# Final layer's residual output: order of units, residual loads in pieces, and a last unit handled in two halves

A Trainium2 kernel in raw Bass, reviewed for correctness before it was run.

## The reference

~~~python
import numpy as np
import jax
import jax.numpy as jnp
def _softmax(x, axis=-1):
    return jax.nn.softmax(x, axis=axis)
def _gelu(x):
    return jax.nn.gelu(x, approximate=True)
def _silu(x):
    return jax.nn.silu(x)
def _sigmoid(x):
    return jax.nn.sigmoid(x)
def _layernorm(x, axis=-1, eps=1e-05):
    m = jnp.mean(x, axis=axis, keepdims=True)
    v = jnp.var(x, axis=axis, keepdims=True)
    return (x - m) / jnp.sqrt(v + eps)
def _scatter_add(tgt, idx, src, axis=0):
    return tgt.at[idx].add(src)
def _segment_sum(src, seg, n):
    return jax.ops.segment_sum(src, seg, n)
kernel_name = 'mk_gnn_preln_d1_gnn_r32_9c816e'
def setup_inputs(seed: int=0):
    np.random.seed(seed)
    _w = jnp.asarray
    def _rec_inputs():
        import jax
        import jax.numpy as jnp
        _gk = jax.random.key(seed)
        x = -0.0003713 + 1 * jax.random.normal(jax.random.fold_in(_gk, 1), (3125, 128), jnp.float32)
        _s = jax.random.randint(jax.random.fold_in(_gk, 2), (50000,), 0, 3125, jnp.int32)
        _d = jax.random.randint(jax.random.fold_in(_gk, 3), (50000,), 0, 3125, jnp.int32)
        _loop = jnp.arange(3125, dtype=jnp.int32)
        src = jnp.concatenate([_s, _d, _loop])
        dst = jnp.concatenate([_d, _s, _loop])
        _o = jnp.argsort(dst, stable=True)
        src = src[_o]
        dst = dst[_o]
        edge_attr_16 = jax.random.uniform(jax.random.fold_in(_gk, 11), (103125, 16), jnp.float32, 0.0, 1)
        return (x, src, dst, edge_attr_16)
    x, src, dst, edge_attr_16 = _rec_inputs()
    def _L0_gnn_setup():
        import jax, jax.numpy as jnp
        import numpy as np
        N_NODES = 3125
        N_EDGES = 50000
        EMB = 128
        EDGE_F = 16
        BN_EPS = 1e-05
        def _gin_conv(x, src, dst, edge_attr, w1, b1, bn_w, bn_b, w2, b2, ew, eb):
            edge_emb = edge_attr @ ew.T + eb
            n = x.shape[0]
            agg_x = jax.ops.segment_sum(x[src], dst, num_segments=n) + x
            agg_e = jax.ops.segment_sum(edge_emb, dst, num_segments=n) + eb
            h = jnp.concatenate([agg_x, agg_e], axis=1)
            h = h @ w1.T + b1
            mean = jnp.mean(h, axis=0)
            var = jnp.mean((h - mean) ** 2, axis=0)
            h = (h - mean) * jax.lax.rsqrt(var + BN_EPS) * bn_w + bn_b
            h = jax.nn.relu(h)
            return h @ w2.T + b2
        key = jax.random.key(seed)
        ks = jax.random.split(key, 12)
        s = 0.05
        x = jax.random.normal(ks[0], (N_NODES, EMB), jnp.float32)
        edge_attr = jax.random.uniform(ks[1], (N_EDGES, EDGE_F), jnp.float32)
        edge_index = jax.random.randint(ks[2], (2, N_EDGES), 0, N_NODES, jnp.int32)
        W1 = jax.random.normal(ks[3], (5, 2 * EMB, 2 * EMB), jnp.float32) * s
        B1 = jax.random.normal(ks[4], (5, 2 * EMB), jnp.float32) * s
        BNW = jax.random.uniform(ks[5], (5, 2 * EMB), jnp.float32, 0.5, 1.5)
        BNB = jax.random.normal(ks[6], (5, 2 * EMB), jnp.float32) * s
        W2 = jax.random.normal(ks[7], (5, EMB, 2 * EMB), jnp.float32) * s
        B2 = jax.random.normal(ks[8], (5, EMB), jnp.float32) * s
        EW = jax.random.normal(ks[9], (5, EMB, EDGE_F), jnp.float32) * s
        EB = jax.random.normal(ks[10], (5, EMB), jnp.float32) * s
        return {'x': x, 'edge_attr': edge_attr, 'W1': W1, 'B1': B1, 'BNW': BNW, 'BNB': BNB, 'W2': W2, 'B2': B2, 'EW': EW, 'EB': EB, 'edge_index': edge_index}
    _L0_gnn_all = _L0_gnn_setup()
    _L0_gnn_in = {k: v for k, v in _L0_gnn_all.items() if k in ('W1', 'B1', 'BNW', 'BNB', 'W2', 'B2', 'EW', 'EB')}
    del _L0_gnn_all
    return {'x': x, 'src': src, 'dst': dst, 'edge_attr_16': edge_attr_16, 'L0_gnn_W1': _L0_gnn_in['W1'], 'L0_gnn_B1': _L0_gnn_in['B1'], 'L0_gnn_BNW': _L0_gnn_in['BNW'], 'L0_gnn_BNB': _L0_gnn_in['BNB'], 'L0_gnn_W2': _L0_gnn_in['W2'], 'L0_gnn_B2': _L0_gnn_in['B2'], 'L0_gnn_EW': _L0_gnn_in['EW'], 'L0_gnn_EB': _L0_gnn_in['EB']}
def reference(x, src, dst, edge_attr_16, L0_gnn_W1, L0_gnn_B1, L0_gnn_BNW, L0_gnn_BNB, L0_gnn_W2, L0_gnn_B2, L0_gnn_EW, L0_gnn_EB):
    import jax
    import jax.numpy as jnp
    def _L0_gnn_ref(x, edge_attr, W1, B1, BNW, BNB, W2, B2, EW, EB, edge_index):
        import jax, jax.numpy as jnp
        import numpy as np
        N_NODES = 3125
        N_EDGES = 50000
        EMB = 128
        EDGE_F = 16
        BN_EPS = 1e-05
        def _gin_conv(x, src, dst, edge_attr, w1, b1, bn_w, bn_b, w2, b2, ew, eb):
            edge_emb = edge_attr @ ew.T + eb
            n = x.shape[0]
            agg_x = jax.ops.segment_sum(x[src], dst, num_segments=n) + x
            agg_e = jax.ops.segment_sum(edge_emb, dst, num_segments=n) + eb
            h = jnp.concatenate([agg_x, agg_e], axis=1)
            h = h @ w1.T + b1
            mean = jnp.mean(h, axis=0)
            var = jnp.mean((h - mean) ** 2, axis=0)
            h = (h - mean) * jax.lax.rsqrt(var + BN_EPS) * bn_w + bn_b
            h = jax.nn.relu(h)
            return h @ w2.T + b2
        src, dst = (edge_index[0], edge_index[1])
        h = x
        for l in range(5):
            h = _gin_conv(h, src, dst, edge_attr, W1[l], B1[l], BNW[l], BNB[l], W2[l], B2[l], EW[l], EB[l])
            if l < 4:
                h = jax.nn.relu(h)
        return h
    edge_index = jnp.stack([src, dst])
    h = jnp.maximum(_layernorm(x, axis=-1), 0.0)
    x = x + _L0_gnn_ref(h, edge_attr_16, L0_gnn_W1, L0_gnn_B1, L0_gnn_BNW, L0_gnn_BNB, L0_gnn_W2, L0_gnn_B2, L0_gnn_EW, L0_gnn_EB, edge_index)
    return x
_drawn_inputs = setup_inputs
def setup_inputs(seed=0):
    import zlib
    import numpy as np
    out = dict(_drawn_inputs(seed))
    spreads = {}
    factors = {}
    for name, (base, spread) in spreads.items():
        noise = np.random.default_rng([zlib.crc32(name.encode()), seed]).standard_normal(out[name].shape)
        drawn = base * np.exp(spread * noise) if base else spread * noise
        out[name] = jnp.asarray(drawn.astype(out[name].dtype))
    for name, factor in factors.items():
        out[name] = (out[name] * factor).astype(out[name].dtype)
    return out
~~~

## The kernel before

This version passed the check below.

Parts that the change does not touch are left out, as marked.

~~~python
import concourse.bass as bass
from concourse import mybir
from contextlib import ExitStack
P = 128
N_NODES, D = 3125, 128
N_EDGES, EDGE_F = 103125, 16
HID = 2 * D
LAYERS = 5
EPS = 1e-5
NODE_TILES = -(-N_NODES // P)
LAST_ROWS = N_NODES - (NODE_TILES - 1) * P
REC = 1 + EDGE_F
GW = 3
SG = 6
SC = SG * GW
COLS = 25 * 7 * SC
STRIPS = COLS // SC
GROUPS = COLS // GW
CHUNKS = 7
CW = COLS // CHUNKS
CSTRIPS = CW // SC
WIN_G = P
WIN = 2 * P
STEP = 8
AW = NODE_TILES * GW
AP = AW + 1
SLOTS = 2
DST_SLOTS = 2
CNT_BANKS = 3
FIRSTS = -(-N_EDGES // WIN) - 1
LIN = (FIRSTS + 1) * WIN
PAIRS = LIN + WIN
FAR = 1 << 20
STRIPS0, GB = 10, 126
BLOCK0 = STRIPS0 * SG
BLOCKS = 1 + -(-(GROUPS - BLOCK0) // GB)
KEYG = BLOCK0 + (BLOCKS - 1) * GB
CHUNK_GROUPS = GROUPS // CHUNKS
OV = 2
KEYS = KEYG + OV * CHUNKS
ROW_TILES = 33
RUN = 11
TILES = ROW_TILES * NODE_TILES
STEPS = -(-(-(-N_EDGES // P)) // RUN)
DW = 40
LEAD = 6
ATTR_PARTS = ((0, 2), (2, 4), (4, 9), (9, 16), (16, 25))
DST_ROWS = (13, 12)
ORDER = -(-N_EDGES // P)
SELF_TILE = TILES
BATCH = 5
PAD_TILES = TILES + NODE_TILES
BATCHES = PAD_TILES // BATCH
UNITS = -(-NODE_TILES // 4)
UW = 4 * P
TERMS = 6
SK = TERMS * REC
PIECES = 2
UPPER = 64
LW = 504
WIDTHS = [min(LW, N_NODES - c * LW) for c in range(CHUNKS)]
WARM_START, WARM_TAIL = 45, 4
LATE = 4
HALVES = [(c, h) for c in range(LATE) for h in range(2)] + [(c, h) for h in range(2) for c in range(LATE, CHUNKS)]
EVICTED = 2 * LATE + 1
FIRST_UNITS = 4
ACT_RELUS, DVE_RELUS = 12, 2
LN_SCALE = 1024.0
TOP = 2.0 ** 14
ALU = mybir.AluOpType
ACT = mybir.ActivationFunctionType
F32, BF16, FP16, I32 = mybir.dt.float32, mybir.dt.bfloat16, mybir.dt.float16, mybir.dt.int32
AX = mybir.AxisListType
W1A, W2T, B1, BNW, BNB, B2 = 0, 256, 512, 514, 516, 518
WP_COLS = 646
W1B, EWB = 0, 256
MP_COLS = 256 + SK
PLUS1, S_A, S_B, M_A, M_B, EPSC, ZERO, LAST, STACK = 0, 1, 2, 3, 4, 5, 6, 7, 8
C_COLS = STACK + SK
ds = bass.ds
STAGE, DST_AT, TAB_AT, X_AT, ATTR_AT = 616, 1640, 1706, 1772, 2028
SUMS_AT, SQUARES_AT, SHIFT_AT, NORM_AT = 7, 20, 34, 36
BOUNDS_TILE = 14
PICK_AT, OV_KEYS_AT, CHECK_AT = 32, 45, 74
PAIR = 2
OV_AT = (56, 60, 74, 98, 124, 148, 170)
SPARE_ROWS, LO_AT = 6, 2250
# ... lines 88 to 131 left out
def gin_program(nc, x, first, dst_lin, pair_lin, order, dst_win, src, dst, attr, consts, wpack, mpack, out, rest_dram, starts, picks):
    assert COLS % CHUNKS == 0 and CW % SC == 0 and CHUNKS % 2 == 1 and UNITS % 2 == 1
    assert SG * AW <= 512 and PAD_TILES % BATCH == 0 and TILES * P >= N_EDGES and STEPS * RUN <= TILES
    with ExitStack() as whole:
        def sem(name):
            return whole.enter_context(nc.semaphore(name))
        def sb(ctx, name, shape, dt):
            return ctx.enter_context(nc.sbuf_tensor(name, shape, dt))
        banks = [whole.enter_context(nc.psum_tensor(f"bank{i}", [P, 512], F32)) for i in range(8)]
# ... lines 141 to 214 left out
        with ExitStack() as ctx:
# ... lines 216 to 381 left out
            with nc.Block() as block:
                @block.sync
                def _(sp):
# ... lines 385 to 404 left out
                    sp.dma_start(x_st[0:LAST_ROWS, NODE_TILES - 1, :],
                                 x[(NODE_TILES - 1) * P:N_NODES, :]).then_inc(s_x, 16)
                    for m in range(3, len(ATTR_PARTS)):
                        attr_rows(m)
# ... lines 409 to 427 left out
                    for c in range(CHUNKS):
# ... lines 429 to 431 left out
                        sp.dma_start(adj[UPPER:UPPER + LAST_ROWS, NODE_TILES - 1, c * CW:(c + 1) * CW],
                                     adj[0:LAST_ROWS, NODE_TILES - 1, c * CW:(c + 1) * CW]).then_inc(s_copy, 16)
                    sp.wait_ge(s_copy, 16 * CHUNKS)
                @block.gpsimd
                def _(pool):
                    nc.gpsimd.iota(thr[:, 0:1], [[0, 1]], base=0, channel_multiplier=GW,
                                   allow_small_or_imprecise_dtypes=True)
# ... lines 439 to 450 left out
                    nc.gpsimd.iota(iota_d, [[1, DW]], base=0, channel_multiplier=0,
                                   allow_small_or_imprecise_dtypes=True).then_inc(s_iota, 1)
                    pool.wait_ge(s_ident0, 1)
                    nc.gpsimd.affine_select(out=ident[:, :], in_=ident[:, :], compare_op=ALU.not_equal, fill=1.0,
                                            base=0, pattern=[[-1, P]], channel_multiplier=1).then_inc(s_ident, 1)
                    def rows(b):
                        pool.wait_ge(s_lidx, min(b, 2) + 1)
                        nc.gpsimd.indirect_dma_start(row_st(b), None, dst_lin.rearrange("(r w) -> r w", w=WIN),
                                                     bass.IndirectOffsetOnAxis(row_i[0:in_block(b), b:b + 1], 0)
                                                     ).then_inc(s_row[b], 16)
                    def pairs(b):
                        pool.wait_ge(s_start, b + 1)
                        nc.gpsimd.indirect_dma_start(pair_st(b), None, pair_lin,
                                                     bass.IndirectOffsetOnAxis(start_i[0:in_block(b), b:b + 1], 0)
                                                     ).then_inc(s_pair[b], 16)
                    def overflow_pairs():
                        pool.wait_ge(s_pick, 1)
                        for i in range(OV):
                            nc.gpsimd.indirect_dma_start(ov_pair[:, i * 2 * WIN_G:(i + 1) * 2 * WIN_G], None, pair_lin,
                                                         bass.IndirectOffsetOnAxis(pick_i[:, i:i + 1], 0)
                                                         ).then_inc(s_ovp[i], 16)
                    def low_piece(i):
                        pool.wait_ge(s_hi, i + 1)
                        nc.gpsimd.tensor_tensor(units(hp, i)[:, :, 1, :], units(x_st, i), units(hp, i)[:, :, 0, :],
                                                ALU.subtract).then_inc(hp_done, 1)
                    def add_overflow(c):
                        if c == 0:
                            pool.wait_ge(s_pcol, 16)
                        cols = [pool.value_load(ov_col[0:1, n:n + 1], min_val=c * CW, max_val=(c + 1) * CW - GW)
                                for n in range(c * OV, (c + 1) * OV)]
                        pool.wait_ge(s_ev, max(strip_at((c + 1) * CSTRIPS - 1), overflow_at(c)) + 1)
                        for i, col in enumerate(cols):
                            nc.gpsimd.tensor_tensor(adj[:, :, ds(col, GW)], adj[:, :, ds(col, GW)],
# ... lines 484 to 497 left out
                    for u in range(STRIPS):
                        if u == PICK_AT:
                            pool.wait_ge(s_step, 3 * SPARE_ROWS)
                            nc.gpsimd.iota(iota_g, [[1, CHUNK_GROUPS]], base=0, channel_multiplier=0,
                                           allow_small_or_imprecise_dtypes=True).then_inc(s_thr, 1)
# ... lines 503 to 508 left out
                        if u == CHECK_AT:
                            pool.wait_ge(s_order, 32)
                            pool.wait_ge(s_step, STEPS)
                            for h in range(2):
                                nc.gpsimd.tensor_tensor(moved[h], order_st(h)[:, 1:], order_st(h)[:, 0:ORDER // 2],
                                                        ALU.subtract).then_inc(s_moved, 1)
                    pool.wait_ge(s_ov, OV * CHUNKS)
                @block.vector
                def _(dve):
                    V = nc.vector
# ... lines 519 to 540 left out
                    def make_keys(pair, hi, rel, lo, a, firsts):
# ... lines 542 to 545 left out
                        V.scalar_tensor_tensor(lo, hi, -float(P // STEP), pair[:, :, 0], ALU.mult, ALU.add).then_inc(s_key, 1)
                        V.scalar_tensor_tensor(a, rel, float(GW), hi, ALU.min, ALU.add).then_inc(s_key, 1)
                    def keys(b):
                        dve.wait_ge(s_pair[b], 16)
# ... lines 550 to 571 left out
                    def overflow_keys():
                        for i in range(OV):
                            dve.wait_ge(s_ovp[i], 16)
                        make_keys(ov_pair.rearrange("p (e c) -> p e c", c=2), ov_hi, ov_rel, ov_lo, ov_a,
                                  [(slice(i * WIN_G, (i + 1) * WIN_G), pick_f[:, 1, i:i + 1]) for i in range(OV)])
                    def one_hots(n, g, tiles):
                        if n >= SLOTS:
                            dve.wait_ge(s_cnt, last_counted(n - SLOTS) + 1)
                        equal(lo_oh[n % SLOTS][:, 0:tiles * P], iota_lo, key_lo[:, g:g + tiles], P, tiles)
                        equal(a_oh[n % SLOTS][:, 0:tiles * AP], iota_a, key_a[:, g:g + tiles], AP, tiles).then_inc(s_oh, 1)
                    dve.wait_ge(s_first, 16)
                    dve.wait_ge(s_thr, 2)
# ... lines 584 to 609 left out
                    for u in range(STRIPS):
# ... lines 611 to 640 left out
                        if u == NORM_AT + 4 * UNITS + 1:
                            dve.wait_ge(s_hi, UNITS)
                            V.tensor_tensor(half_of(1), x_st[0:LAST_ROWS, NODE_TILES - 1, :], half_of(0),
                                            ALU.subtract).then_inc(hp_done, 1)
# ... lines 645 to 648 left out
                        if u == CHECK_AT + 24:
                            dve.wait_ge(s_all, 1)
                            V.tensor_scalar(flag[:, :], stack_ps[0:1, 0:1], 0.5, None, ALU.is_ge).then_inc(s_flag, 1)
                    dve.wait_ge(l_wp, 16)
                    w1 = wp[:, W1A:W1A + HID]
                    V.tensor_scalar(w1, w1, 1.0 / LN_SCALE, None, ALU.mult).then_inc(w1_scaled, 1)
                    dve.wait_ge(s_cnt, strip_at(STRIPS - 1) + 1)
                    bound_parts(V, steps, uw0, ab0, ub0)
# ... lines 657 to 662 left out
                def _(pe):
# ... lines 664 to 666 left out
                    def transposes(b):
# ... lines 668 to 678 left out
                        last.then_inc(s_tr, 1)
                    def counts(n, batch, first, tiles, own=None):
                        pe.wait_ge(s_oh, batch + 1)
                        if n >= CNT_BANKS:
# ... lines 683 to 730 left out
                    for u in range(STRIPS):
# ... lines 732 to 760 left out
                        for c, k in agg0_steps(u):
                            if k == 0:
                                pe.wait_ge(s_ov, OV * (c + 1))
                                pe.wait_ge(hp_done, UNITS)
                                if c >= 2:
                                    pe.wait_ge(s_agg0_ev, c - 1)
# ... lines 767 to 787 left out
                def _(act):
# ... lines 789 to 804 left out
                    def high_piece(i):
                        act.wait_ge(s_y, min(4 * i + 4, NODE_TILES))
                        nc.scalar.activation(units(hp, i)[:, :, 0, :], units(x_st, i), ACT.Copy).then_inc(s_hi, 1)
                    def chunk_out(c):
# ... lines 809 to 927 left out
            GCHAIN = 3
            with nc.If(general > 0):
                with nc.Block() as block:
                    @block.sync
                    def _(sp):
# ... lines 933 to 946 left out
                        last_rest = rest_dram[:, (NODE_TILES - 1) * COLS:NODE_TILES * COLS]
                        sp.dma_start(last_rest[UPPER:UPPER + LAST_ROWS, :], last_rest[0:LAST_ROWS, :]).then_inc(s_gcopy, 16)
                        sp.wait_ge(s_gcopy, 16)
                        sp.dma_start(adj[UPPER:UPPER + LAST_ROWS, NODE_TILES - 1, :],
                                     adj[0:LAST_ROWS, NODE_TILES - 1, :]).then_inc(s_gcopy, 16)
                        sp.wait_ge(s_gcopy, 32)
                        with sp.Fori(0, CHUNKS) as c:
# ... lines 954 to 956 left out
                    @block.gpsimd
                    def _(pool):
                        nc.gpsimd.memset(g_zero, 0.0)
                        nc.gpsimd.iota(g_first, [[GW, SG]], base=0, channel_multiplier=0,
# ... lines 961 to 964 left out
                    def _(dve):
                        V = nc.vector
                        dve.wait_ge(s_gset, 1)
                        with dve.Fori(0, STRIPS) as u:
                            with dve.Fori(0, BATCHES) as t:
# ... lines 970 to 989 left out
                                dve.wait_ge(s_gcnt, u * BATCHES + t + 1)
                            V.tensor_scalar(g_first, g_first, float(SC), None, ALU.add).then_inc(s_gnext, 1)
                            dve.wait_ge(s_gev, u + 1)
                            for g in range(SG):
# ... lines 994 to 1068 left out
        with ExitStack() as ctx:
# ... lines 1070 to 1072 left out
            row = sb(ctx, "bound_row", [P, 4, D], F32)
            ones = sb(ctx, "ones2", [P, P], F32)
            stats = sb(ctx, "bn_stats", [P, 2, CHUNKS * 6], F32)
            small = sb(ctx, "bn_small", [P, 28], F32)
            mv = small[:, 0:4].rearrange("p (h s) -> p h s", h=2)
            ab = small[:, 4:8]
            sd, rstd, scale, ub = (small[:, a:a + 2] for a in range(8, 16, 2))
            means, ms, shift = (small[:, a:a + 4].rearrange("p (h s) -> p h s", h=2) for a in range(16, 28, 4))
            x_res = hp_t[:, 0:2 * NODE_TILES * D].bitcast(F32).rearrange("p (k f) -> p k f", k=NODE_TILES)
            agg_ps, edge_ps, bound_ps = (banks[3], banks[0]), banks[1], banks[2]
            w2_ps = banks[0:FIRST_UNITS]
            w1_ps = [banks[4:6], banks[6:8]]
            def w1_bank(c, h):
                if (c, h) == (CHUNKS - 1, 1):
                    return w1_ps[0][0][:, P:P + WIDTHS[c]]
                return w1_ps[c % 2][h][:, 0:WIDTHS[c]]
            def columns(c):
                return slice(c * LW, c * LW + WIDTHS[c])
            l_x = sem("residual_loaded")
            rest_loaded = sem("count_rest_loaded")
            rest_free = sem("count_rest_buffer_free")
            ones_done = sem("ones_made")
            agg_done = sem("agg_done")
            agg_ev = sem("agg_evacuated")
            w1_done = sem("w1_done")
            h1_ev = sem("h1_evacuated")
            st_done = sem("bn_stats_done")
            mv_done = sem("bn_moments_done")
            sd_done = sem("bn_deviation_done")
            dve_relu_done = sem("dve_relu_done")
            bn_c = sem("bn_chain")
            bn_ready = sem("bn_ready")
            relu_done = sem("relu_done")
            w2_done = sem("w2_done")
            t_done = sem("bias_added")
            hi_done = sem("high_piece_done")
            xb_done = sem("residual_with_bias")
            o_done = sem("out_added")
            o_st = sem("out_stored")
            BN_STEPS = 8
            RELU_WAITS = (
                ((1, 0), (5, 0)),
                ((2, 0), (0, 1)),
                ((3, 0), (6, 0)),
                ((4, 0), (8, 0)),
                ((9, 2), (10, 0)),
                ((11, 0), (12, 0)),
                ((11, 0), (12, 0)),
            )
            WSTEPS = 16
            def tiles_of(u):
                return 1 if u == UNITS - 1 else 4
            def rows_of(u):
                return LAST_ROWS if u == UNITS - 1 else P
            def unit_view(half, u):
                k, r = tiles_of(u), rows_of(u)
                if u == UNITS - 1:
                    return tail[0:r, half * D:(half + 1) * D].rearrange("p (k f) -> p k f", k=k)
                return h1[0:r, half, u * UW:u * UW + k * P].rearrange("p (k f) -> p k f", k=k)
            def w2_view(u):
                k, r = tiles_of(u), rows_of(u)
                return w2_ps[u % FIRST_UNITS][0:r, 0:k * P].rearrange("p (k f) -> p k f", k=k)
            def hp_view(u, piece):
                k, r = tiles_of(u), rows_of(u)
                return hp[0:r, u * 4:u * 4 + k, piece, :]
            def sums_of(c):
                return h1[:, 1, columns(c)]
            def later(l):
                return not (isinstance(l, int) and l == 0)
            with nc.Block() as block:
                @block.sync
                def _(sp):
                    def load_layer(l):
                        sp.wait_ge(hp_done, (l + 1) * UNITS)
                        sp.dma_start(mp, mpack[ds(l, 1)].rearrange("a p c -> (a p) c")).then_inc(l_mp, 16)
                        sp.dma_start(wp[:, :], wpack[ds(l, 1)].rearrange("a p c -> (a p) c")).then_inc(l_wp, 16)
                        with sp.If(general > 0):
                            for c, w in enumerate(WIDTHS):
                                with sp.Fori(0, NODE_TILES) as k:
                                    sp.wait_ge(rest_free, ((l - 1) * CHUNKS + c) * NODE_TILES + k + 1)
                                    sp.dma_start(rest_view(c, w), rest_dram[:, ds(k * COLS + c * LW, w)]
                                                 ).then_inc(rest_loaded, 16)
                    with sp.Fori(1, LAYERS) as l:
                        load_layer(l)
                    sp.wait_ge(agg_done, (LAYERS - 1) * CHUNKS)
                    sp.dma_start(x_res[:, 0:NODE_TILES - 1, :],
                                 x[0:(NODE_TILES - 1) * P, :].rearrange("(k p) f -> p k f", p=P)).then_inc(l_x, 16)
                    sp.dma_start(x_res[0:LAST_ROWS, NODE_TILES - 1, :],
                                 x[(NODE_TILES - 1) * P:N_NODES, :]).then_inc(l_x, 16)
                    for u in range(UNITS):
                        sp.wait_ge(o_done, u + 1)
                        if u < UNITS - 1:
                            sp.dma_start(out[u * UW:(u + 1) * UW, :].rearrange("(k p) f -> p k f", p=P),
                                         unit_view(1, u)).then_inc(o_st, 16)
                        else:
                            sp.dma_start(out[u * UW:N_NODES, :], tail[0:LAST_ROWS, D:2 * D]).then_inc(o_st, 16)
                    sp.wait_ge(o_st, 16 * UNITS)
                @block.tensor
                def _(pe):
                    def aggregate(l, c, b):
                        n, w = (l - 1) * CHUNKS + c, WIDTHS[c]
                        if c < 2:
                            pe.wait_ge(t_done, (l - 1) * UNITS + FIRST_UNITS + c)
                        else:
                            pe.wait_ge(agg_ev, n - 1)
                        def products(k, stop):
                            for s in pieces_of(k):
                                last = nc.tensor.matmul(agg_ps[b][:, 0:w], hp[:, k, s, :], adj[:, k, c * LW:c * LW + w],
                                                        start=(k == 0 and s == 0), stop=stop and s == pieces_of(k)[-1])
                            return last
                        for k in range(NODE_TILES - 1):
                            if c == 0 and k % 4 == 0:
                                pe.wait_ge(hp_done, l * UNITS + k // 4 + 1)
                            products(k, False)
                        if c == 0:
                            pe.wait_ge(hp_done, (l + 1) * UNITS)
                        with pe.If(general > 0):
                            for k in range(NODE_TILES):
# ... lines 1191 to 1198 left out
                    def hidden(l, c, halves=(0, 1)):
# ... lines 1200 to 1202 left out
                        for h in halves:
                            if (c, h) == (CHUNKS - 1, 1):
                                pe.wait_ge(st_done, l * len(HALVES) + half_at(c, 0) + 1)
                            elif c >= 2:
                                pe.wait_ge(h1_ev, l * EVICTED + 2 * (c - 2) + h + 1)
                            nc.tensor.matmul(w1_bank(c, h), m6[:, h * P:(h + 1) * P], s6[:, columns(c)],
                                             start=True, stop=False)
                        if later(l):
                            pe.wait_ge(agg_ev, (l - 1) * CHUNKS + c + 1)
                        for h in halves:
                            nc.tensor.matmul(w1_bank(c, h), wp[:, W1A + h * P:W1A + (h + 1) * P], sums_of(c),
                                             start=False, stop=True).then_inc(w1_done, 1)
                    def late_halves(l):
                        for c in range(LATE, CHUNKS):
                            hidden(l, c, (1,))
                    def edge_weights(l):
                        pe.wait_ge(l_mp, (l + 1) * 16)
                        edge_weight_product(pe, edge_ps).then_inc(m_ps, 1)
                    def relus_wait(l, u, h):
                        act_n, dve_n = RELU_WAITS[u][h]
                        if act_n:
                            pe.wait_ge(relu_done, l * ACT_RELUS + act_n)
                        if dve_n:
                            pe.wait_ge(dve_relu_done, l * DVE_RELUS + dve_n)
                    def project(l, u, h):
                        relus_wait(l, u, h)
                        r = rows_of(u)
                        for j in range(tiles_of(u)):
                            a = u * UW + j * P
                            last = nc.tensor.matmul(w2_ps[u % FIRST_UNITS][0:r, j * P:(j + 1) * P], h1[:, h, a:a + r],
                                                    wp[:, W2T + h * P:W2T + (h + 1) * P], start=(h == 0 and j == 0),
                                                    stop=(h == 1), skip_group_check=True)
                        return last
                    def projections(l, final):
                        if not final:
                            pe.wait_ge(w2_scaled, l + 1)
                        for u in range(FIRST_UNITS):
                            project(l, u, 0)
                        for u in range(FIRST_UNITS):
                            project(l, u, 1).then_inc(w2_done, 1)
                        for u in range(FIRST_UNITS, UNITS):
                            if final:
                                pe.wait_ge(o_done, u - FIRST_UNITS + 1)
                            else:
                                pe.wait_ge(t_done, l * UNITS + u - FIRST_UNITS + 1)
                            project(l, u, 0)
                            project(l, u, 1).then_inc(w2_done, 1)
                    def layer(l, final):
                        aggregate(l, 0, 0)
                        edge_weights(l)
                        aggregate(l, 1, 1)
                        hidden(l, 0)
                        aggregate(l, 2, 0)
                        hidden(l, 1)
                        if not final:
                            bounds(pe, l, ones[:, :], uw[:, :], bound_ps)
                        for c in range(3, CHUNKS):
                            aggregate(l, c, c % 2)
                            hidden(l, c - 1, (0, 1) if c - 1 < LATE else (0,))
                        hidden(l, CHUNKS - 1, (0,))
                        late_halves(l)
                        projections(l, final)
                    pe.wait_ge(ones_done, 1)
                    pe.sem_inc(rest_free, 1)
                    for c in range(CHUNKS):
                        hidden(0, c, (0, 1) if c < LATE else (0,))
                    late_halves(0)
                    projections(0, False)
# ... lines 1271 to 1274 left out
                def _(act):
# ... lines 1276 to 1279 left out
                    def evac_h1(l, c, h):
                        act.wait_ge(st_done, l * len(HALVES) + half_at(c, h) + 1)
                        nc.scalar.activation(h1[:, h, columns(c)], w1_bank(c, h), ACT.Identity,
                                             bias=wp[:, B1 + h:B1 + h + 1]).then_inc(h1_ev, 1)
# ... lines 1284 to 1296 left out
                    def high_piece(l, u):
                        act.wait_ge(t_done, l * UNITS + u + 1)
                        nc.scalar.activation(hp_view(u, 0), unit_view(0, u), ACT.Relu).then_inc(hi_done, 1)
                    def normalise(l, final):
                        deviation(l, 0)
                        act.wait_ge(bn_ready, 2 * l + 1)
                        for u in range(3):
                            relu(0, u * UW, (u + 1) * UW)
                        deviation(l, 1)
                        relu(0, 3 * UW, 4 * UW)
                        act.wait_ge(bn_ready, 2 * l + 2)
                        relu(1, 0, UW)
                        relu(1, 2 * UW, 3 * UW)
                        relu(1, 3 * UW, LATE * LW)
                        relu_bank(4, 1)
                        if not final:
                            high_piece(l, 0)
                        relu_bank(5, 0)
                        if not final:
                            high_piece(l, 1)
                        relu_bank(5, 1)
                        relu_bank(6, 0)
                        relu_bank(6, 1)
                        if not final:
                            for u in range(2, UNITS):
                                high_piece(l, u)
                    def layer(l, final):
                        act.wait_ge(l_wp, (l + 1) * 16)
                        evac_agg(l, 0, 0)
                        for c in range(1, CHUNKS):
                            evac_agg(l, c, c % 2)
                            evac_early(l, c - 1)
                        normalise(l, final)
                    for c in range(CHUNKS):
                        evac_early(0, c)
                    normalise(0, False)
                    for l in range(1, LAYERS - 1):
                        layer(l, False)
                    layer(LAYERS - 1, True)
                @block.gpsimd
                def _(pool):
                    nc.gpsimd.memset(ones[:, :], 1.0).then_inc(ones_done, 1)
                    pool.wait_ge(l_wp, 16 * LAYERS)
                    pool.wait_ge(l_x, 32)
                    for u in range(UNITS):
                        k, r = tiles_of(u), rows_of(u)
                        v = x_res[0:r, 4 * u:4 * u + k, :]
                        nc.gpsimd.tensor_tensor(v, v, wp[0:r, B2:B2 + D].unsqueeze(1).to_broadcast([r, k, D]),
                                                ALU.add).then_inc(xb_done, 1)
                @block.vector
                def _(dve):
                    V = nc.vector
                    def weights(l, final):
                        steps = Steps(dve, w_chain, (l - 1) * WSTEPS)
                        dve.wait_ge(l_wp, (l + 1) * 16)
                        w1 = wp[:, W1A:W1A + HID]
                        V.tensor_scalar(w1, w1, inv[:, 0:1], None, ALU.mult).then_inc(w1_scaled, 1)
                        dve.wait_ge(m_ps, l + 1)
                        edge_weight_pieces(V, steps, mt, edge_ps)
                        if final:
                            return steps
                        bound_parts(V, steps, uw[:, :], ab, ub)
                        return steps
                    def statistics(l, c, h):
                        dve.wait_ge(w1_done, l * len(HALVES) + half_at(c, h) + 1)
                        V.bn_stats(stats[:, h, ds(c * 6, 6)], w1_bank(c, h)).then_inc(st_done, 1)
                    def bn(l, h, steps):
                        one = slice(h, h + 1)
                        dve.wait_ge(st_done, l * len(HALVES) + half_at(CHUNKS - 1, h) + 1)
                        V.bn_aggr(mv[:, h, :], stats[:, h, :]).then_inc(mv_done, 1)
                        dve.wait_ge(mv_done, 2 * l + h + 1)
# ... lines 1368 to 1375 left out
                    def relu(l, h, a, b, steps):
                        v = h1[:, h, a:b]
                        steps.then(V.tensor_scalar(v, v, scale[:, h:h + 1], shift[:, h, 0:1], ALU.mult, ALU.add))
                        V.tensor_scalar(v, v, 0.0, None, ALU.max).then_inc(dve_relu_done, 1)
                    def normalise(l):
                        steps = Steps(dve, bn_c, l * BN_STEPS)
                        dve.wait_ge(l_c, 16)
                        for h in range(2):
                            for c in range(LATE, CHUNKS):
                                statistics(l, c, h)
                            bn(l, h, steps)
                        dve.wait_ge(bn_ready, 2 * l + 2)
                        dve.wait_ge(h1_ev, (l + 1) * EVICTED)
                        relu(l, 1, UW, 2 * UW, steps)
                        relu(l, 0, 4 * UW, (LATE + 1) * LW, steps)
                        assert steps.n == BN_STEPS
                    def add_bias(l, u):
                        k, r = tiles_of(u), rows_of(u)
                        dve.wait_ge(w2_done, l * UNITS + u + 1)
                        V.tensor_tensor(unit_view(0, u), w2_view(u),
                                        wp[0:r, B2:B2 + D].unsqueeze(1).to_broadcast([r, k, D]), ALU.add).then_inc(t_done, 1)
                    def low_piece(l, u):
                        dve.wait_ge(hi_done, l * UNITS + u + 1)
                        low = hp_view(u, 1) if u < UNITS - 1 else half_of(1).unsqueeze(1)
                        V.scalar_tensor_tensor(low, unit_view(0, u), 0.0, hp_view(u, 0), ALU.max,
                                               ALU.subtract).then_inc(hp_done, 1)
                    def residual(l, u):
                        k, r = tiles_of(u), rows_of(u)
                        dve.wait_ge(w2_done, l * UNITS + u + 1)
                        dve.wait_ge(xb_done, u + 1)
                        V.tensor_tensor(unit_view(1, u), w2_view(u), x_res[0:r, 4 * u:4 * u + k, :],
                                        ALU.add).then_inc(o_done, 1)
                    def layer(l, final):
                        if later(l):
                            steps = weights(l, final)
                        for c in range(LATE):
                            for h in range(2):
                                statistics(l, c, h)
                            if not later(l) or final:
                                continue
                            if c == 1:
                                scale_of_bound(V, dve, steps, row, bound_ps, l)
                            if c == 2:
                                scale_weights(V, steps, row)
                            if c == 3:
                                scale_back(V, steps, row)
                                assert steps.n == WSTEPS
                        normalise(l)
                        if final:
                            for u in range(UNITS):
                                residual(l, u)
                            return
                        for u in range(UNITS + 1):
                            if u < UNITS:
                                add_bias(l, u)
                            if u >= 1:
                                low_piece(l, u - 1)
                    layer(0, False)
                    for l in range(1, LAYERS - 1):
                        layer(l, False)
                    layer(LAYERS - 1, True)
def kernel(x, src, dst, edge_attr_16, L0_gnn_W1, L0_gnn_B1, L0_gnn_BNW, L0_gnn_BNB, L0_gnn_W2, L0_gnn_B2,
           L0_gnn_EW, L0_gnn_EB):
    import numpy as np
    import concourse.bacc as bacc
    from concourse.bass_utils import run_bass_kernel_spmd
    def by_tile(a, fill, own=None):
        a = np.asarray(a)
        pad = np.full((PAD_TILES * P,) + a.shape[1:], fill, a.dtype)
        pad[:N_EDGES] = a
        if own is not None:
            pad[SELF_TILE * P:SELF_TILE * P + N_NODES] = own
        return np.ascontiguousarray(np.moveaxis(pad.reshape((PAD_TILES, P) + a.shape[1:]), 1, 0))
    rec = np.ones((N_EDGES, REC), np.float32)
# ... lines 1450 to 1458 left out
    order = np.stack([far[p * ORDER:(p + 1) * ORDER + 1] for p in range(P)])
    tiles = np.array([window_of(t // RUN, t % RUN) + DW // 2 for t in range(TILES)], np.int32).repeat(P)
    tiles[:N_EDGES] = np.asarray(dst)
    dst_win = np.ascontiguousarray(tiles.reshape(TILES, P).T)
# ... lines 1463 to 1494 left out
    ins = [nc.dram_tensor(n, a.shape, mybir.dt.from_np(a.dtype), kind="ExternalInput").ap() for n, a in arrays.items()]
    out = nc.dram_tensor("out", (N_NODES, D), F32, kind="ExternalOutput").ap()
    def scratch(name, shape, dt):
        return nc.dram_tensor(name, shape, dt, kind="Internal").ap()
# ... lines 1499 to 1503 left out
~~~

## The change

The change shortens the tail of the last layer. The residual `x` is loaded in one piece per unit, each with its own semaphore, so that GpSimd can add the bias as soon as a piece lands. The short unit of 53 rows moves ahead of the last full unit. That full unit is finished in two halves, so the residual add and the store of its first two tiles overlap the matmuls of the other two.

~~~diff
--- before.py
+++ after.py
@@ -51,8 +51,11 @@
 BATCH = 5
 PAD_TILES = TILES + NODE_TILES
 BATCHES = PAD_TILES // BATCH
 UNITS = -(-NODE_TILES // 4)
+LAST_ORDER = list(range(UNITS - 2)) + [UNITS - 1, UNITS - 2]
+PARTS = [(u, 4 * u, min(4 * u + 4, NODE_TILES)) for u in LAST_ORDER[:-1]]
+PARTS += [(UNITS - 2, 4 * UNITS - 8, 4 * UNITS - 6), (UNITS - 2, 4 * UNITS - 6, 4 * UNITS - 4)]
 UW = 4 * P
 TERMS = 6
 SK = TERMS * REC
 PIECES = 2
@@ -1087,9 +1090,9 @@
                     return w1_ps[0][0][:, P:P + WIDTHS[c]]
                 return w1_ps[c % 2][h][:, 0:WIDTHS[c]]
             def columns(c):
                 return slice(c * LW, c * LW + WIDTHS[c])
-            l_x = sem("residual_loaded")
+            l_x = [sem(f"residual{u}_loaded") for u in range(UNITS)]
             rest_loaded = sem("count_rest_loaded")
             rest_free = sem("count_rest_buffer_free")
             ones_done = sem("ones_made")
             agg_done = sem("agg_done")
@@ -1103,8 +1106,9 @@
             bn_c = sem("bn_chain")
             bn_ready = sem("bn_ready")
             relu_done = sem("relu_done")
             w2_done = sem("w2_done")
+            half_done = sem("last_unit_first_half_done")
             t_done = sem("bias_added")
             hi_done = sem("high_piece_done")
             xb_done = sem("residual_with_bias")
             o_done = sem("out_added")
@@ -1154,20 +1158,22 @@
                                                  ).then_inc(rest_loaded, 16)
                     with sp.Fori(1, LAYERS) as l:
                         load_layer(l)
                     sp.wait_ge(agg_done, (LAYERS - 1) * CHUNKS)
-                    sp.dma_start(x_res[:, 0:NODE_TILES - 1, :],
-                                 x[0:(NODE_TILES - 1) * P, :].rearrange("(k p) f -> p k f", p=P)).then_inc(l_x, 16)
-                    sp.dma_start(x_res[0:LAST_ROWS, NODE_TILES - 1, :],
-                                 x[(NODE_TILES - 1) * P:N_NODES, :]).then_inc(l_x, 16)
-                    for u in range(UNITS):
-                        sp.wait_ge(o_done, u + 1)
+                    for u in LAST_ORDER:
                         if u < UNITS - 1:
-                            sp.dma_start(out[u * UW:(u + 1) * UW, :].rearrange("(k p) f -> p k f", p=P),
-                                         unit_view(1, u)).then_inc(o_st, 16)
+                            sp.dma_start(x_res[:, 4 * u:4 * u + 4, :],
+                                         x[u * UW:(u + 1) * UW, :].rearrange("(k p) f -> p k f", p=P)).then_inc(l_x[u], 16)
+                        else:
+                            sp.dma_start(x_res[0:LAST_ROWS, 4 * u, :], x[u * UW:N_NODES, :]).then_inc(l_x[u], 16)
+                    for n, (u, a, b) in enumerate(PARTS):
+                        sp.wait_ge(o_done, n + 1)
+                        if u < UNITS - 1:
+                            sp.dma_start(out[a * P:b * P, :].rearrange("(k p) f -> p k f", p=P),
+                                         h1[:, 1, a * P:b * P].rearrange("p (k f) -> p k f", f=D)).then_inc(o_st, 16)
                         else:
                             sp.dma_start(out[u * UW:N_NODES, :], tail[0:LAST_ROWS, D:2 * D]).then_inc(o_st, 16)
-                    sp.wait_ge(o_st, 16 * UNITS)
+                    sp.wait_ge(o_st, 16 * len(PARTS))
                 @block.tensor
                 def _(pe):
                     def aggregate(l, c, b):
                         n, w = (l - 1) * CHUNKS + c, WIDTHS[c]
@@ -1223,12 +1229,12 @@
                         if act_n:
                             pe.wait_ge(relu_done, l * ACT_RELUS + act_n)
                         if dve_n:
                             pe.wait_ge(dve_relu_done, l * DVE_RELUS + dve_n)
-                    def project(l, u, h):
+                    def project(l, u, h, tiles=None):
                         relus_wait(l, u, h)
                         r = rows_of(u)
-                        for j in range(tiles_of(u)):
+                        for j in tiles or range(tiles_of(u)):
                             a = u * UW + j * P
                             last = nc.tensor.matmul(w2_ps[u % FIRST_UNITS][0:r, j * P:(j + 1) * P], h1[:, h, a:a + r],
                                                     wp[:, W2T + h * P:W2T + (h + 1) * P], start=(h == 0 and j == 0),
                                                     stop=(h == 1), skip_group_check=True)
@@ -1239,13 +1245,20 @@
                         for u in range(FIRST_UNITS):
                             project(l, u, 0)
                         for u in range(FIRST_UNITS):
                             project(l, u, 1).then_inc(w2_done, 1)
+                        if final:
+                            for u in LAST_ORDER[FIRST_UNITS:-1]:
+                                pe.wait_ge(o_done, u - FIRST_UNITS + 1)
+                                project(l, u, 0)
+                                project(l, u, 1).then_inc(w2_done, 1)
+                            u = LAST_ORDER[-1]
+                            project(l, u, 0)
+                            project(l, u, 1, (0, 1)).then_inc(half_done, 1)
+                            project(l, u, 1, (2, 3)).then_inc(w2_done, 1)
+                            return
                         for u in range(FIRST_UNITS, UNITS):
-                            if final:
-                                pe.wait_ge(o_done, u - FIRST_UNITS + 1)
-                            else:
-                                pe.wait_ge(t_done, l * UNITS + u - FIRST_UNITS + 1)
+                            pe.wait_ge(t_done, l * UNITS + u - FIRST_UNITS + 1)
                             project(l, u, 0)
                             project(l, u, 1).then_inc(w2_done, 1)
                     def layer(l, final):
                         aggregate(l, 0, 0)
@@ -1336,10 +1349,10 @@
                 @block.gpsimd
                 def _(pool):
                     nc.gpsimd.memset(ones[:, :], 1.0).then_inc(ones_done, 1)
                     pool.wait_ge(l_wp, 16 * LAYERS)
-                    pool.wait_ge(l_x, 32)
-                    for u in range(UNITS):
+                    for u in LAST_ORDER:
+                        pool.wait_ge(l_x[u], 16)
                         k, r = tiles_of(u), rows_of(u)
                         v = x_res[0:r, 4 * u:4 * u + k, :]
                         nc.gpsimd.tensor_tensor(v, v, wp[0:r, B2:B2 + D].unsqueeze(1).to_broadcast([r, k, D]),
                                                 ALU.add).then_inc(xb_done, 1)
@@ -1398,13 +1411,17 @@
                         dve.wait_ge(hi_done, l * UNITS + u + 1)
                         low = hp_view(u, 1) if u < UNITS - 1 else half_of(1).unsqueeze(1)
                         V.scalar_tensor_tensor(low, unit_view(0, u), 0.0, hp_view(u, 0), ALU.max,
                                                ALU.subtract).then_inc(hp_done, 1)
-                    def residual(l, u):
-                        k, r = tiles_of(u), rows_of(u)
-                        dve.wait_ge(w2_done, l * UNITS + u + 1)
-                        dve.wait_ge(xb_done, u + 1)
-                        V.tensor_tensor(unit_view(1, u), w2_view(u), x_res[0:r, 4 * u:4 * u + k, :],
+                    def residual(l, n):
+                        u, a, b = PARTS[n]
+                        r, part = rows_of(u), slice(a - 4 * u, b - 4 * u)
+                        if n == UNITS - 1:
+                            dve.wait_ge(half_done, 1)
+                        else:
+                            dve.wait_ge(w2_done, l * UNITS + min(n + 1, UNITS))
+                        dve.wait_ge(xb_done, min(n + 1, UNITS))
+                        V.tensor_tensor(unit_view(1, u)[:, part, :], w2_view(u)[:, part, :], x_res[0:r, a:b, :],
                                         ALU.add).then_inc(o_done, 1)
                     def layer(l, final):
                         if later(l):
                             steps = weights(l, final)
@@ -1421,10 +1438,10 @@
                                 scale_back(V, steps, row)
                                 assert steps.n == WSTEPS
                         normalise(l)
                         if final:
-                            for u in range(UNITS):
-                                residual(l, u)
+                            for n in range(len(PARTS)):
+                                residual(l, n)
                             return
                         for u in range(UNITS + 1):
                             if u < UNITS:
                                 add_bias(l, u)
~~~

## The check

The check is the build for the chip, then a run in the instruction-level simulator with its race detector on. The run must end, and the outputs must be finite and agree with the reference within bounds. The ways it can end:

A. it passes
B. a data race: two accesses to the same memory (SBUF, PSUM or DRAM) that nothing orders, a PSUM bank conflict among them
C. a semaphore race: a wait that different increments can meet, or an increment or clear that is not ordered with a wait and can change what the wait sees
D. deadlock or hang: instructions wait on each other for ever, whether the build finds the cycle, the simulator stops, or the run times out
E. NaN or inf turns up in an output or on the way
F. wrong values: finite, but they differ from the reference by more than the check allows
G. a read of memory that was never written or still holds another tile's data, or an access out of bounds
H. the build refuses the kernel: no space, an operand or instruction that the hardware rules do not allow, or a check of the builder such as low-precision accumulation
I. the chip stops the program with an error

## The review, before the run

The constants come first. `NODE_TILES` is 25, `UNITS` is 7 and `LAST_ROWS` is 53. `LAST_ORDER` is [0,1,2,3,4,6,5]. `PARTS` has eight entries: units 0 to 4 whole, (6,24,25), (5,20,22) and (5,22,24).

**Residual loads.** Seven DMAs each raise their own `l_x[u]` by 16, and GpSimd waits `pool.wait_ge(l_x[u], 16)` in the same order. Unit 5 covers x rows 2560 to 3071, and unit 6 covers 3072 to 3124. The loads still follow `sp.wait_ge(agg_done, (LAYERS - 1) * CHUNKS)`, so the reuse of `hp_t` is ordered as before. Safe.

**Counts.** `xb_done` reaches 7 in `LAST_ORDER`, and `min(n + 1, UNITS)` matches that. `w2_done` gains one each for units 0, 1, 2, 3, 4, 6, then 5. Part 5 (unit 6) waits for `l*7+6`, and part 7 waits for `l*7+7`. `half_done` rises once and is waited on once. `o_done` reaches 8, and the stores total 16*8 with a matching final wait. Seven more semaphores are unlikely to exhaust the 256 on the core, of which some are reserved. No cycle of waits appears.

**Reuse of banks between units.** `w2_ps` is banks 0 to 3, indexed `u % FIRST_UNITS`.
- Unit 4 takes bank 0 after `o_done >= 1`.
- Unit 6 takes bank 2 after `o_done >= 3`.
- Unit 5 takes bank 1 with no wait of its own, but PE has already passed `o_done >= 3`, so part 1's read is finished. Safe.

**SBUF overlap in the last unit.** Part 6 writes `h1[:, 1, 2560:2816]`. The remaining half-1 matmuls read 2816 to 3071. Each half-1 tile is read before its columns are overwritten. The part stores read exactly the columns written, after `o_done`. Safe.

**Accumulation.** Only h = 0, j = 0 has `start`. Tiles 1 to 3 of h = 0 find their bits clear and overwrite; all h = 1 tiles accumulate. Splitting the h = 1 loop does not change this. The values would be right if the accesses were serial.

**PSUM in the last unit: least trust.** PE issues `project(l, u, 1, (0, 1)).then_inc(half_done, 1)` and then goes straight on to `project(l, u, 1, (2, 3)).then_inc(w2_done, 1)`.

Both halves are in `w2_ps[5 % 4]`, which is bank 1, all 128 partitions. Tiles 0 and 1 are columns 0 to 255, and tiles 2 and 3 are columns 256 to 511.

On `half_done >= 1`, with `xb_done` also satisfied, VectorE runs part 6. That instruction reads `w2_view(5)[:, 0:2, :]`, which is bank 1, columns 0 to 255. Nothing makes PE wait for this read, and the read does not wait for `w2_done`. A PE write and a VectorE read of one bank, in all four quadrants, are therefore unordered.

The Trainium skill's page "PSUM — Partial Sum Buffer" says that such a pair collides even at disjoint columns, and that accesses must be guarded by bank and quadrant.

The timing gives no shelter either. `h1` goes by a sync-queue DMA to the fp32 `out`, so it is fp32 and the two remaining matmuls are not brief. VectorE has only the small unit-6 add to do while PE runs six matmuls for unit 5, so it is probably already waiting at `half_done`.

The older code avoids exactly this case. `(CHUNKS - 1, 1)` shares bank 4 with `(CHUNKS - 1, 0)` at other columns, and PE first waits on `st_done` for the VectorE read. The new split has no such wait. Putting the second half in a free bank, or holding the read until `w2_done`, would close it.

**Other points.** Shapes agree: [128,2,128] for the halves and [53,1,128] for the tail. Each add has only one PSUM operand. No numeric change is expected.

Chances: A 15%, B 77%, C 2%, D 1%, E 1%, F 1%, G 1%, H 1%, I 1%.
Forecast: B

## The result

The version failed with a data race.

~~~text
PsumBankConflict: PSUM bank conflict (core 0): DVE READ(bank1) and the earlier PE WRITE(bank1) both use PSUM bank 1, partitions 0-31, and nothing orders them: the earlier instruction is PE instruction #4348 and engine DVE is only synchronized with PE instructions through #4346. Two engines may not access one 2048-byte PSUM bank within the same 32-partition quadrant at the same time, reads included and whether or not their bytes overlap (here partitions 0-127 on PE and 0-127 on DVE): the bank is one single-ported RAM per partition and the hardware does not arbitrate. On trn2 the NEFF runs to completion and NRT reports TRAINIUM_NC_ERROR_TYPE_PSUM_COLLISION (NRT_EXEC_COMPLETED_WITH_ERR, code 1004), a colliding read can return corrupted data and a colliding Activation or DVE write is mostly dropped; measured for every pairing of a PE write, an Activation read or write and a DVE read or write in one block, clean across quadrants and across banks. Order the two with a semaphore wait, or put them on different banks. (neuron-cc's scheduler fences such pairs, in a pass concourse does not run; Tile serializes the accesses to each PSUM bank.)
Prior Instruction I-9800 :  PE Matmult out=[dt.float32@bank1_set+384:[[512, 128], [1, 128]]] in=[dt.float32@weights_set+384:[[646, 128], [1, 128]], dt.float32@h1_set+6094:[[6300, 128], [1, 128]]] start_tensor_calc=False stop_tensor_calc=True tile_size=(128, 128) tile_position=(0, 0)  update:S[w2_done]++1
Current Instruction I-10695 : DVE TensorTensor wait:S[residual_with_bias]>=7 out=[dt.float32@h1_set+5710:[[6300, 128], [1, 256]]] in=[dt.float32@bank1_set:[[512, 128], [1, 256]], dt.float32@h_pieces_set+2560:[[3200, 128], [1, 256]]] op=AluOpType.add  update:S[out_added]++1
~~~

## The repair

A later version passed the same check. Against the failing version:

~~~diff
--- before.py
+++ after.py
@@ -1101,19 +1101,18 @@
             h1_ev = sem("h1_evacuated")
             st_done = sem("bn_stats_done")
             mv_done = sem("bn_moments_done")
             sd_done = sem("bn_deviation_done")
             dve_relu_done = sem("dve_relu_done")
             bn_c = sem("bn_chain")
             bn_ready = sem("bn_ready")
             relu_done = sem("relu_done")
             w2_done = sem("w2_done")
-            half_done = sem("last_unit_first_half_done")
             t_done = sem("bias_added")
             hi_done = sem("high_piece_done")
             xb_done = sem("residual_with_bias")
             o_done = sem("out_added")
             o_st = sem("out_stored")
             BN_STEPS = 8
             RELU_WAITS = (
                 ((1, 0), (5, 0)),
                 ((2, 0), (0, 1)),
@@ -1224,43 +1223,41 @@
                     def edge_weights(l):
                         pe.wait_ge(l_mp, (l + 1) * 16)
                         edge_weight_product(pe, edge_ps).then_inc(m_ps, 1)
                     def relus_wait(l, u, h):
                         act_n, dve_n = RELU_WAITS[u][h]
                         if act_n:
                             pe.wait_ge(relu_done, l * ACT_RELUS + act_n)
                         if dve_n:
                             pe.wait_ge(dve_relu_done, l * DVE_RELUS + dve_n)
-                    def project(l, u, h, tiles=None):
+                    def project_tiles(l, u, h, bank, first, end):
                         relus_wait(l, u, h)
                         r = rows_of(u)
-                        for j in tiles or range(tiles_of(u)):
-                            a = u * UW + j * P
-                            last = nc.tensor.matmul(w2_ps[u % FIRST_UNITS][0:r, j * P:(j + 1) * P], h1[:, h, a:a + r],
+                        for j, k in enumerate(range(first, end)):
+                            last = nc.tensor.matmul(bank[0:r, j * P:(j + 1) * P], h1[:, h, k * P:k * P + r],
                                                     wp[:, W2T + h * P:W2T + (h + 1) * P], start=(h == 0 and j == 0),
                                                     stop=(h == 1), skip_group_check=True)
                         return last
+                    def project(l, u, h):
+                        return project_tiles(l, u, h, w2_ps[u % FIRST_UNITS], 4 * u, 4 * u + tiles_of(u))
                     def projections(l, final):
                         if not final:
                             pe.wait_ge(w2_scaled, l + 1)
                         for u in range(FIRST_UNITS):
                             project(l, u, 0)
                         for u in range(FIRST_UNITS):
                             project(l, u, 1).then_inc(w2_done, 1)
                         if final:
-                            for u in LAST_ORDER[FIRST_UNITS:-1]:
-                                pe.wait_ge(o_done, u - FIRST_UNITS + 1)
-                                project(l, u, 0)
-                                project(l, u, 1).then_inc(w2_done, 1)
-                            u = LAST_ORDER[-1]
-                            project(l, u, 0)
-                            project(l, u, 1, (0, 1)).then_inc(half_done, 1)
-                            project(l, u, 1, (2, 3)).then_inc(w2_done, 1)
+                            for n in range(FIRST_UNITS, len(PARTS)):
+                                u, a, b = PARTS[n]
+                                pe.wait_ge(o_done, n - FIRST_UNITS + 1)
+                                project_tiles(l, u, 0, w2_ps[n % FIRST_UNITS], a, b)
+                                project_tiles(l, u, 1, w2_ps[n % FIRST_UNITS], a, b).then_inc(w2_done, 1)
                             return
                         for u in range(FIRST_UNITS, UNITS):
                             pe.wait_ge(t_done, l * UNITS + u - FIRST_UNITS + 1)
                             project(l, u, 0)
                             project(l, u, 1).then_inc(w2_done, 1)
                     def layer(l, final):
                         aggregate(l, 0, 0)
                         edge_weights(l)
                         aggregate(l, 1, 1)
@@ -1409,25 +1406,22 @@
                                         wp[0:r, B2:B2 + D].unsqueeze(1).to_broadcast([r, k, D]), ALU.add).then_inc(t_done, 1)
                     def low_piece(l, u):
                         dve.wait_ge(hi_done, l * UNITS + u + 1)
                         low = hp_view(u, 1) if u < UNITS - 1 else half_of(1).unsqueeze(1)
                         V.scalar_tensor_tensor(low, unit_view(0, u), 0.0, hp_view(u, 0), ALU.max,
                                                ALU.subtract).then_inc(hp_done, 1)
                     def residual(l, n):
                         u, a, b = PARTS[n]
                         r, part = rows_of(u), slice(a - 4 * u, b - 4 * u)
-                        if n == UNITS - 1:
-                            dve.wait_ge(half_done, 1)
-                        else:
-                            dve.wait_ge(w2_done, l * UNITS + min(n + 1, UNITS))
+                        dve.wait_ge(w2_done, l * UNITS + n + 1)
                         dve.wait_ge(xb_done, min(n + 1, UNITS))
-                        V.tensor_tensor(unit_view(1, u)[:, part, :], w2_view(u)[:, part, :], x_res[0:r, a:b, :],
-                                        ALU.add).then_inc(o_done, 1)
+                        done = w2_ps[n % FIRST_UNITS][0:r, 0:(b - a) * P].rearrange("p (k f) -> p k f", f=P)
+                        V.tensor_tensor(unit_view(1, u)[:, part, :], done, x_res[0:r, a:b, :], ALU.add).then_inc(o_done, 1)
                     def layer(l, final):
                         if later(l):
                             steps = weights(l, final)
                         for c in range(LATE):
                             for h in range(2):
                                 statistics(l, c, h)
                             if not later(l) or final:
                                 continue
                             if c == 1:
~~~

## Which parts matter

Each of these was run through the same check:

- only the part of the repair at lines 1418 to 1424 (from `if n == UNITS - 1:`) of the failing version: failed with a data race, as before
- the repair without its part at lines 1110 to 1110 (from `half_done = sem("last_unit_first_half_done")`) of the failing version: passed the check

## Why

**The fault.** The final layer splits unit 5 into two halves that share one PSUM bank. These two lines run back to back on PE:

`project(l, u, 1, (0, 1)).then_inc(half_done, 1)`
`project(l, u, 1, (2, 3)).then_inc(w2_done, 1)`

Both write `w2_ps[u % FIRST_UNITS]`, which for u = 5 is bank 1. The first call ends columns 0 to 255, and the second adds into columns 256 to 511. VectorE handles the first half as n = 6. There it takes the branch `dve.wait_ge(half_done, 1)`, waits for `xb_done` of 7, and reads bank 1, columns 0 to 255. Nothing orders that read against the second call. PE waits for no VectorE semaphore between the two calls, and the read does not wait for `w2_done`.

**How the message arises.** The DVE instruction writes `h1_set+5710`. Rows of `h1` are 6300 elements, so half 1 starts at 3150, and 5710 is 3150 + 2560, the start of tile 20. Its input is 256 columns of bank 1, so it is the part (5, 20, 22).

The PE instruction writes `bank1_set+384` and reads `h1_set+6094`, which is 3150 + 23 * 128. It also raises `w2_done`. That makes it tile 3 of unit 5 for h = 1, the last matmul of the second call. PE instruction #4348 is that matmul. DVE is synchronised only through #4346, which fits the matmul that raised `half_done`. The columns are disjoint, but the rule goes by bank and quadrant.

**What removes it.** The repair picks the bank by part, through `w2_ps[n % FIRST_UNITS]`, on both PE and VectorE. Parts 4 to 7 now use banks 0, 1, 2 and 3. PE first waits for `o_done` of n - 3, so the previous reader of that bank is finished: 1, 2, 3 and 4. VectorE can read bank 2 for part 6 while PE writes bank 3 for part 7.

The counts close. `w2_done` rises eight times in the final layer, and the wait becomes `l * UNITS + n + 1`, at most 28 + 8 = 36. Each part opens its own accumulation with `start` at j = 0, in a bank that holds no open group. This is a cure, because the conflicting accesses no longer share a bank, and the overlap of the halves is kept.

**What the partial runs show.** The change to `residual` alone still failed with a data race. In that mixture VectorE takes unit 6 from bank 1 while PE still puts unit 5 there, so by the code a conflict on bank 1 remains. The change to `residual` is therefore not enough without a change on PE. By the code the two sides must also change together, since they must name the same bank.

The repair with the `half_done` declaration left in place passed, so deleting it is only tidying. The wrapper `project` keeps the same banks and tiles for the other layers and has no part in the cure.

**Not settled.** Which pair of instructions raced in the partial run is not printed. The PE changes alone were not run. A smaller repair would keep bank 1 and make part 6 wait for `w2_done` of `l * UNITS + UNITS`. By the code that orders the read after PE's last write to the bank, but it gives up the overlap; it was not run.

## On a chip

If the read and the matmuls overlap in time, the fault does harm on a chip. The skill page on PSUM reports a matmul write against a VectorE read in one bank and quadrant as a hardware error (status 1004), at disjoint columns too, and says that colliding readers mostly get wrong data. Whether the two overlap on each run of this kernel is not shown.

## The review in hindsight

The review was right, and it named the PE call and the VectorE read that the message reports. The deciding step was to put both halves in `w2_ps[5 % 4]`, and then to ask what PE waits for between the `half_done` call and the `w2_done` call: "Nothing makes PE wait for this read". It did not let disjoint columns count as safety. It also found the older code's guard for the same situation, the `st_done` wait before `(CHUNKS - 1, 1)` shares a bank with `(CHUNKS - 1, 0)`.

Of its two proposed remedies, a separate bank for the second half is the idea the repair uses, and holding the read until `w2_done` was not run.

One step was not needed. The estimate that VectorE "is probably already waiting at `half_done`" rests on timing that no run shows, and the message lists the matmul as the earlier access. What the message reports is the missing order.

## What to carry to other kernels

When a unit of work is split so that its first half can be consumed early, check whether both halves lie in one PSUM bank. Disjoint columns do not help: two engines that share a bank and a 32-partition quadrant must be ordered. A semaphore raised between the halves orders the reader after the first half only. If the second half gets its own bank, check that PE waits for that bank's previous reader, that the half opens its own accumulation there with `start`, and that the producer and the consumer name the same bank.
